# A change to a kernel

A Trainium2 kernel in raw Bass. Each change is traced through the code before it is run; then its result is given, and at the end why.

## The inputs

The reference program's inputs, by name, type and shape:

~~~text
x: float32 [8, 256, 320]
ctx_768: float32 [8, 77, 192]
L0_xattn_Wq: float32 [320, 320]
L0_xattn_Wk: float32 [192, 320]
L0_xattn_Wv: float32 [192, 320]
L0_xattn_Wq_ca: float32 [4, 320]
L0_xattn_Wk_ca: float32 [192, 320]
L0_xattn_Wv_ca: float32 [192, 320]
L0_xattn_Wout: float32 [320, 320]
L0_xattn_b_out: float32 [320]
L1_xattn_Wq: float32 [320, 320]
L1_xattn_Wk: float32 [192, 320]
L1_xattn_Wv: float32 [192, 320]
L1_xattn_Wo: float32 [320, 320]
L1_xattn_bo: float32 [320]
~~~

## The kernel

This version passes the check below. Parts that the changes do not touch are left out, as marked.

~~~python
import concourse.bass as bass
from concourse import mybir
from contextlib import ExitStack
import numpy as np
B, SQ, H = 8, 256, 320
CTX, CAD, T = 77, 192, 4
QT = SQ // 128
CK = CAD // 2
HEADS0, D0, KEYS0 = 8, 40, CTX - T
HEADS1, D1, KEYS1 = 20, 16, CTX
HG0 = [3, 3, 2]
G0 = [h * D0 for h in HG0]
CCOL = HEADS0 * CAD
NC = CCOL // 128
PAIRS = HEADS0 // 2
HT = HEADS0 * T
SCALE0, SCALE1 = float(D0) ** -0.5, float(D1) ** -0.5
CA_ROW = 96
STACK = 9
WQ0C, WOC, WQ1C = H + CA_ROW - G0[2] + HT, 384, 384
KB, XK = 220, HEADS0 * (D0 + 1) + 24
HEADS_OF_TILE = [[0, 2, 4], [1, 3, 5], [6, 7]]
STRIPS1 = [(t, s) for t in range(3) for s in range(4)]
SLOTS, LAST = B + 2, B - 1
KT0 = 3 * WQ0C
def offsets(sizes):
    return [sum(sizes[:i]) for i in range(len(sizes))]
GO0, HO0 = offsets(G0), offsets(HG0)
SMALL = {"ident": 128, "head0": 3, "head8k": 24, "head8v": 24, "head96": HEADS0, "par": 2, "bias1": 3}
def job_order():
    out = []
    def jobs(batch, name, *idx):
        out.extend((name, i, batch) for i in (idx or (0,)))
# ... lines 34 to 113 left out
JOB = job_order()
# ... lines 115 to 142 left out
def xattn_kernel(nc, t):
    f32, f32r, bf16 = mybir.dt.float32, mybir.dt.float32r, mybir.dt.bfloat16
    ALU, ACT, AX = mybir.AluOpType, mybir.ActivationFunctionType, mybir.AxisListType.X
    es = ExitStack()
    with es:
        def sb(name, shape, dt=f32):
            return es.enter_context(nc.sbuf_tensor(name, shape, dt))
        def sem(name):
            return es.enter_context(nc.semaphore(name))
        def flat(buf):
            return buf if len(buf.shape) == 2 else buf[:, :, :].rearrange("p a n -> p (a n)")
        small = sb("small", [128, sum(SMALL.values())])
# ... lines 155 to 191 left out
        u0, u1, uc = sb("u0", [128, 4, SQ]), sb("u1", [128, 5, SQ]), sb("uc", [128, PAIRS, CAD])
        rb0, rb1, rbc = sb("rb0", [128, 3, SQ]), sb("rb1", [128, 3, SQ]), sb("rbc", [128, PAIRS, CAD])
        den0, rec0 = sb("den0", [128, 16]), sb("rec0", [128, 16])
        den1, rec1 = sb("den1", [128, 40]), sb("rec1", [128, 40])
# ... lines 196 to 201 left out
        def inside(buf, at=0, n=H):
            return buf[0:CK, at:at + 2 * n].rearrange("p (j n) -> p j n", j=2)
        kp1flat = flat(kp1)
        enc = flat(u1)[0:CK, 0:2 * B * CTX].rearrange("p (j b k) -> p j b k", j=2, b=B)
        wk0, wv0, wk1 = inside(v1, 3 * PAIRS * 128), inside(flat(atu1)), inside(flat(q1), 0, WQ1C)
        ca_whole = kp1flat[0:3 * HT, 0:B * CAD]
        wkca, wvca = (inside(kp1flat, B * CAD + 2 * H * i) for i in range(2))
        wv1 = inside(flat(rb1))
        wq0t = v1[0:120, 0:3 * PAIRS * 128].rearrange("p (g n) -> p g n", g=3)
        wq0w = prob[:, 0:3 * WQ0C].rearrange("p (g n) -> p g n", g=3)
        wo0w, wq1w, wo1w = (flat(x1all)[:, a:a + n].rearrange("p (g n) -> p g n", g=3)
                            for a, n in ((0, 3 * WOC), (3 * WOC, 3 * WQ1C), (0, 3 * H)))
        kt0lo = prob[0:120, KT0:KT0 + 3 * B * KEYS0].rearrange("p (b g k) -> p b g k", g=3, b=B)
        sel_whole = flat(uc)[:, 0:6 * KEYS1]
        k2bd, v2bd = u0, atu0
        v2whi = flat(at1hi).rearrange("p (a n) -> p a n", a=2)
        v2wlo = flat(at0lo).rearrange("p (a n) -> p a n", a=2)
        spare = flat(xkeys)
        vz, onez = spare[0:KEYS1, 0:HEADS1 * 32], spare[0:KEYS1, HEADS1 * 32:HEADS1 * 32 + 64]
        whole, rden = u0[:, 0:3, :], flat(uc).rearrange("p (k q) -> p k q", q=SQ)
        lasthi, lastlo = at0hi, at0lo
        bank = [es.enter_context(nc.psum_tensor(f"bank{i}", [128, 512], f32)) for i in range(8)]
        def dram(name, shape):
            return nc.dram_tensor(name, shape, f32, kind="Internal").ap()
# ... lines 226 to 229 left out
        r0_d, r1_d, rc_d = dram("rec0_scratch", (2, 4 * SQ)), dram("rec1_scratch", (4, 5 * SQ)), dram("recc_scratch", (2, PAIRS * CAD))
        full = [sem(f"bank{i}_full") for i in range(8)]
        free = [sem(f"bank{i}_drained") for i in range(8)]
        enc_in, wk0_in, wv0_in, wkca_in, wk1_in, wv1_in, wq0t_in = (
            sem(n) for n in ("enc_loaded", "wk0_loaded", "wv0_loaded", "wkca_loaded", "wk1_loaded", "wv1_loaded", "wq0t_loaded"))
        wq0_in, wq1_in, wo0_in, wo1_in = (sem(n) for n in ("wq0_loaded", "wq1_loaded", "wo0_loaded", "wo1_loaded"))
        ca_in, small_in, sel_in, expand_in = (sem(n) for n in ("ca_loaded", "small_loaded", "sel_loaded", "expand_loaded"))
        whi_ready, wlo_ready, sel_ready = sem("weights_high_ready"), sem("weights_low_ready"), sem("sel_ready")
        ca_hi, ca_split = sem("ca_high"), sem("ca_split")
        khi_ready, k2v2_masked = sem("k0_high_ready"), sem("k2_v2_masked")
        v2whi_ready = sem("v2w_high_ready")
        pool_init, dve_init, k_st, v2w_st = sem("pool_buffers_initialised"), sem("dve_buffers_initialised"), sem("k0_stored"), sem("v2w_stored")
# ... lines 242 to 250 left out
        rb0_in, rb1_in, rbc_in = (sem(n) for n in ("rb0_spread", "rb1_spread", "rbc_spread"))
        at0_ready, u0_st, u1_st = (sem(n) for n in ("at0_normalised", "u0_stored", "u1_stored"))
        at0hi_ready, at0lo_ready, at1hi_ready, at1lo_ready = (sem(n) for n in ("at0hi_ready", "at0lo_ready", "at1hi_ready", "at1lo_ready"))
        at1_step = sem("at1_normalised")
        v2w_in, hsc_ready = sem("v2w_loaded"), sem("hsc_ready")
        xlo_step, x1lo_step, at1lo_step, at0lo_zero = (sem(n) for n in ("xlo_step", "x1lo_step", "at1lo_step", "at0lo_zeroed"))
        soft2, e2_ready, p2_ready = sem("soft2_step"), sem("e2_ready"), sem("p2_ready")
        m_rounded, m_split = sem("negm1_rounded"), sem("negm1_split")
        vz_clear, vz_ready = sem("vz_cleared"), sem("vz_ready")
        lasthi_ready, lastlo_ready = sem("last_high_ready"), sem("last_low_ready")
        ex_hi, out_st = sem("expanded_high"), sem("out_stored")
        def is_full(eng, name, i, batch):
            n = JOB[name, i, batch]
            eng.wait_ge(full[n % 8], n // 8 + 1)
        def drained(eng, name, batch, *idx):
            for i in idx:
                n = JOB[name, i, batch]
                eng.wait_ge(free[n % 8], n // 8 + 1)
        def ps_of(name, i, batch):
            return bank[JOB[name, i, batch] % 8]
        def free_of(name, i, batch):
            return free[JOB[name, i, batch] % 8]
        def full_of(name, i, batch):
            return full[JOB[name, i, batch] % 8]
        block = es.enter_context(nc.Block())
        @block.sync
        def _(sp):
            def load_xt(b):
                sp.dma_start(xt[b % 2][:, :, :], t["xt"][b]).then_inc(xt_in, 16)
            def load_xkeys(b):
                sp.dma_start(flat(xkeys), t["xkeys"][b]).then_inc(xkeys_in, 16)
            def load_k0s(b):
                sp.dma_start(k0s[b % 2][0:2 * D0, :, :].bitcast(f32).rearrange("p (h g) k -> p h (g k)", g=3),
                             k_d.rearrange("(h d) v b n -> (d v) b h n", d=D0)[:, b]).then_inc(k0s_in[b % 2], 16)
                sp.dma_start(k0s[b % 2][2 * D0:3 * D0, :, :].bitcast(f32).rearrange("p (h g) k -> p h (g k)", g=3),
                             klo_d.rearrange("(h d) b n -> d b h n", d=D0)[:, b]).then_inc(k0s_in[b % 2], 16)
            def weight(dst, name, done):
                sp.dma_start(dst, t[name].rearrange("(j p) n -> p j n", p=CK)).then_inc(done, 16)
            sp.dma_start(enc.rearrange("p j b k -> p j (b k)"), t["enc"].rearrange("(j p) n -> p j n", p=CK)).then_inc(enc_in, 16)
            weight(wk0, "wk0", wk0_in)
            load_xt(0)
            sp.dma_start(wq0w, t["wq0"]).then_inc(wq0_in, 16)
            sp.dma_start(small[:, :], t["small"]).then_inc(small_in, 16)
            sp.dma_start(ca_whole, t["ca"]).then_inc(ca_in, 16)
            weight(wv0, "wv0", wv0_in)
            weight(wkca, "wkca", wkca_in)
            weight(wvca, "wvca", wkca_in)
            sp.dma_start(wo0w, t["wo0"]).then_inc(wo0_in, 16)
            sp.dma_start(wq0t, t["wq0t"]).then_inc(wq0t_in, 16)
            drained(sp, "K0", 0, *range(6))
            for dst, part in ((k_d[:, 0], kt0hi[:, :, :, :].bitcast(f32)), (k_d[:, 1], kt0hi[:, :, :, :].bitcast(f32)), (klo_d, kt0lo)):
                sp.dma_start(dst.rearrange("r b n -> r (b n)"), part.rearrange("p b g k -> p (b g k)")).then_inc(k_st, 16)
            for i in range(SLOTS):
                b, c, d, e = i, i - 1, i - 2, i - 3
                s1, s2, s3, s4 = b < B, 0 <= c < B, 0 <= d < B, 0 <= e < B
                def load_rows1():
                    sp.wait_ge(u1_st, 64 * (d + 1))
                    if d:
                        sp.wait_ge(at1lo_ready, d)
                    rows = u1_d.rearrange("s j d q -> (s j d) q")
                    sp.dma_start(atu1[:, 0:2, :], rows[0:256].rearrange("(a p) q -> p a q", p=128)).then_inc(at1u_in, 16)
                    for odd in range(2):
                        sp.dma_start(atu1[64 * odd:64 * odd + 64, 2, :], rows[256:320]).then_inc(at1u_in, 16)
                def spread_reciprocals1():
                    sp.wait_ge(rec1_st, 16 * (d + 1))
                    if d:
                        sp.wait_ge(at1hi_ready, d)
                    heads = r1_d.rearrange("s (j q) -> (s j) q", q=SQ)
                    for k in range(2):
                        sp.dma_start(rb1[:, k, :], heads[8 * k:8 * k + 8].unsqueeze(1).to_broadcast([8, D1, SQ])).then_inc(rb1_in, 16)
                    for odd in range(2):
                        sp.dma_start(rb1[64 * odd:64 * odd + 64, 2, :], heads[16:20].unsqueeze(1).to_broadcast([4, D1, SQ])).then_inc(rb1_in, 16)
                def gather_channel(n):
                    drained(sp, "CU", n, 0, 1)
                    sp.dma_start(denc[:, :], uc[D0:128:64, :, :]).then_inc(denc_in, 16)
                def store_out(n):
                    drained(sp, *(("OUT", n, 0, 1) if n < LAST else ("OUL", n, 0, 1, 2)))
                    sp.dma_start(t["out"][n], x1[n % 3]).then_inc(out_st, 16)
                def load_v2w(n):
                    sp.dma_start(wo0[96:128, :, 2, :].bitcast(f32), v_d[n]).then_inc(v2w_in, 16)
                def store_channel_reciprocals(n):
                    sp.wait_ge(recc_ready, n + 1)
                    sp.dma_start(rc_d.rearrange("e n -> (e n)").rearrange("(p n) -> p n", p=128), recc[:, :]).then_inc(recc_st, 16)
                def spread_channel_reciprocals(n):
                    sp.wait_ge(recc_st, 16 * (n + 1))
                    for odd in range(2):
                        sp.dma_start(rbc[64 * odd:64 * odd + 48, :, :].rearrange("p a c -> p (a c)"),
                                     rc_d[odd].unsqueeze(0).to_broadcast([48, PAIRS * CAD])).then_inc(rbc_in, 16)
                if s2 and s1:
# ... lines 340 to 360 left out
                def gather_layer1():
                    drained(sp, "PV1", d, 0, 1, 2)
                    sp.dma_start(den1[:, :], u1[D1:128:32, :, :]).then_inc(den1_in, 16)
# ... lines 364 to 369 left out
                if i == 0:
# ... lines 371 to 375 left out
                    sp.dma_start(wq1w, t["wq1"]).then_inc(wq1_in, 16)
                    sp.dma_start(flat(expand), t["expand"]).then_inc(expand_in, 16)
                if s3 and not s4:
                    gather_layer1()
# ... lines 380 to 434 left out
                    if b == LAST:
                        store_out(e)
                if d == LAST:
                    store_out(d)
            sp.wait_ge(out_st, 16 * B)
        @block.tensor
        def _(pe):
            mm, tr = nc.tensor.matmul, nc.tensor.transpose
            opened = [0]
            def use(name, i, batch):
                n = JOB[name, i, batch]
                assert n == opened[0], (name, i, batch)
                opened[0] += 1
                if n >= 8:
                    pe.wait_ge(free[n % 8], n // 8)
                return bank[n % 8]
            def products(out, whi, wlo, hi, lo, cols):
                for k in range(2):
                    mm(out, whi[:, k, cols], hi[:, k, :], start=k == 0, stop=False)
                    mm(out, whi[:, k, cols], lo[:, k, :], start=False, stop=False)
                    mm(out, wlo[:, k, cols], hi[:, k, :], start=False, stop=False)
                mm(out, whi[:, 2, cols], hi[:, 2, :], start=False, stop=False)
                return mm(out, wlo[:, 2, cols], hi[:, 2, :], start=False, stop=True)
            def setup_k0():
                pe.wait_ge(enc_in, 16)
                pe.wait_ge(wk0_in, 16)
                for i in range(6):
                    g, half = divmod(i, 2)
                    ps = use("K0", i, 0)
                    for j in range(2):
                        last = mm(ps[0:G0[g], 0:4 * KEYS0], wk0[:, j, GO0[g]:GO0[g] + G0[g]],
                                  enc[:, j, 4 * half:4 * half + 4, 0:KEYS0], start=j == 0, stop=j == 1)
                    last.then_inc(full_of("K0", i, 0), 1)
            def setup_k1():
                pe.wait_ge(wk1_in, 16)
                for i in range(6):
                    m, half = divmod(i, 2)
                    ps = use("K1", i, 0)
                    for j in range(2):
                        last = mm(ps[:, 0:4 * KEYS1], wk1[:, j, 128 * m:128 * m + 128], enc[:, j, 4 * half:4 * half + 4, :], start=j == 0, stop=j == 1)
                    last.then_inc(full_of("K1", i, 0), 1)
            def setup_v(name, w, keys, first, last_):
                for b in range(first, last_):
                    ps = use(name, b, 0)
                    for j in range(2):
                        last = mm(ps[0:keys, 0:H], enc[:, j, b, 0:keys], w[:, j, :], start=j == 0, stop=j == 1)
                    last.then_inc(full_of(name, b, 0), 1)
            def setup_ca():
                pe.wait_ge(wkca_in, 32)
                for i, w in enumerate((wkca, wvca)):
                    ps = use("CA", i, 0)
                    for g in range(3):
                        for j in range(2):
                            last = mm(ps[0:G0[g], g * B * T:(g + 1) * B * T], w[:, j, GO0[g]:GO0[g] + G0[g]],
                                      enc[:, j, :, KEYS0:CTX], start=j == 0, stop=j == 1)
                    last.then_inc(full_of("CA", i, 0), 1)
            def setup_ca_products():
# ... lines 492 to 508 left out
            for i in range(SLOTS):
                b, c, d, f = i, i - 1, i - 2, i - 3
                s1, s2, s3, s4 = b < B, 0 <= c < B, 0 <= d < B, 0 <= f < B
                def layer1_scores(first, last_):
                    jobs = [(use("SC1", j, d), j) + STRIPS1[j] for j in range(first, last_)]
                    heads = 2 if first < 8 else 1
                    for e in range(heads):
                        for ps, j, t_, s in jobs:
                            r = slice(32 * s, 32 * s + 32)
                            mm(ps[0:KEYS1, e * SQ:(e + 1) * SQ], kp1[r, d, (2 * t_ + e) * KEYS1:(2 * t_ + e + 1) * KEYS1], q1[r, t_, :], start=True, stop=False)
                        for ps, j, t_, s in jobs:
                            last = mm(ps[0:KEYS1, e * SQ:(e + 1) * SQ], sel[32 * s:32 * s + 12, 2 * t_ + e, :], mt1[32 * s:32 * s + 12, :],
                                      start=False, stop=True)
                            if e == heads - 1:
                                last.then_inc(full_of("SC1", j, d), 1)
                def ca_maxima(first, last_):
                    for j in range(first, last_):
                        ps = use("CS", j, b)
                        for e in range(2):
                            k = (2 * j + e) * 128
                            last = mm(ps[:, e * SQ:(e + 1) * SQ], cast[0:96, k:k + 128], gst[0:96, :], start=True, stop=True)
                        last.then_inc(full_of("CS", j, b), 1)
                def output_projection(k, f):
                    pe.wait_ge(at1hi_ready, f + 1)
                    pe.wait_ge(at1lo_ready, f + 1)
                    ps = use("OUT", k, f)
                    if k == 0:
                        for m in range(2):
                            last = products(ps[:, m * SQ:(m + 1) * SQ], wo1hi, wo1lo, at1hi, at1lo, slice(128 * m, 128 * m + 128))
                    else:
                        last = products(ps[0:64, 0:SQ], wo1hi, wo1lo, at1hi, at1lo, slice(256, 320))
                    last.then_inc(full_of("OUT", k, f), 1)
                def channel_products():
                    pe.wait_ge(hsc_ready, c + 1)
                    if c == 0:
                        drained(pe, "WK2", 0, 0, 1)
                    ps = use("S2", 0, c)
                    for half in range(2):
                        for p in range(PAIRS):
                            last = mm(ps[0:96, half * HT:(half + 1) * HT], uc[:, p, half * 96:(half + 1) * 96], wk2[:, p, c * HT:(c + 1) * HT],
                                      start=p == 0, stop=p == PAIRS - 1)
                    last.then_inc(full_of("S2", 0, c), 1)
                def expansion():
                    pe.wait_ge(p2_ready, c + 1)
                    if c == 0:
                        pe.wait_ge(expand_in, 16)
                    ps = use("EX", 0, c)
                    for half in range(2):
                        last = mm(ps[0:HT, 0:SQ], p2[:, half * HEADS0:(half + 1) * HEADS0, :].rearrange("p h t -> p (h t)"),
                                  expand[:, half, :], start=half == 0, stop=half == 1)
                    last.then_inc(full_of("EX", 0, c), 1)
                def output_projection_0():
                    if c == 0:
                        pe.wait_ge(whi_ready, 4)
                        pe.wait_ge(wlo_ready, 4)
                    pe.wait_ge(at0hi_ready, c + 1)
                    pe.wait_ge(at0lo_ready, c + 1)
                    pe.wait_ge(v2w_in, 16 * (c + 1))
                    outs = [use("O", m, c)[:, 0:SQ] for m in range(3)]
                    for m in range(3):
                        cols = slice(128 * m, 128 * m + 128)
                        for k in range(2):
                            mm(outs[m], wo0hi[0:120, k, cols], at0hi[0:120, k, :], start=k == 0, stop=False)
                            mm(outs[m], wo0hi[0:120, k, cols], at0lo[0:120, k, :], start=False, stop=False)
                            mm(outs[m], wo0lo[0:120, k, cols], at0hi[0:120, k, :], start=False, stop=False)
                    drained(pe, "EX", c, 0)
                    for m in range(3):
                        cols = slice(128 * m, 128 * m + 128)
                        mm(outs[m], wo0hi[:, 2, cols], at0hi[:, 2, :], start=False, stop=False)
                        mm(outs[m], wo0hi[:, 2, cols], at0lo[:, 2, :], start=False, stop=False)
                        mm(outs[m], wo0lo[:, 2, cols], at0hi[:, 2, :], start=False, stop=True).then_inc(full_of("O", m, c), 1)
                if d == LAST - 1:
                    output_projection(0, f)
                if i == 0:
                    setup_k0()
                    pe.wait_ge(whi_ready, 1)
                    pe.wait_ge(wlo_ready, 1)
                if s1:
                    pe.wait_ge(xhi_ready, b + 1)
                    pe.wait_ge(xlo_ready, b + 1)
                    ps = use("Q", 0, b)
                    for g in range(2):
                        last = products(ps[0:120, g * SQ:(g + 1) * SQ], wq0hi, wq0lo, xhi, xlo, slice(GO0[g], GO0[g] + 120))
                    last.then_inc(full_of("Q", 0, b), 1)
                if s3:
                    pe.wait_ge(m_split, d + 1)
                    ps = use("M1", 0, d)
                    for q in range(QT):
                        last = tr(ps[:, q * 128:(q + 1) * 128], negm1[:, q, :], ident[:, :])
                    last.then_inc(full_of("M1", 0, d), 1)
                if s2 and not s1:
                    channel_products()
                if s1:
                    ps = use("Q", 1, b)
                    products(ps[:, 0:SQ], wq0hi, wq0lo, xhi, xlo, slice(240, 368)).then_inc(full_of("Q", 1, b), 1)
                if i == 0:
                    pe.wait_ge(wv0_in, 16)
                    setup_v("V0", wv0, KEYS0, 0, 3)
                if i == 1:
# ... lines 608 to 615 left out
                def last_values(k):
                    drained(pe, "SC1", d, *range(4 * k, 4 * k + 4))
                    if k == 0:
                        pe.wait_ge(vz_ready, 1)
                    for name in ("DN", "PVD"):
                        ps = use(name, k, d)
                        for h2 in range(2):
                            for s in range(4):
                                h = 8 * k + 2 * (s if k < 2 else s % 2) + h2
                                w = onez[:, 32 * h2:32 * h2 + 32] if name == "DN" else vz[:, 32 * h:32 * h + 32]
                                last = mm(ps[32 * s:32 * s + 32, 0:SQ], w, p1[:, h, :], start=h2 == 0, stop=h2 == 1)
                        last.then_inc(full_of(name, k, d), 1)
# ... lines 628 to 644 left out
                if s1:
                    pe.wait_ge(q0hi_ready, b + 1)
                    pe.wait_ge(kbd0_ready, b + 1)
                    for j in range(3):
                        ps = use("SM", j, b)
                        for q, g in (((j, 0), (j, 1)) if j < 2 else ((0, 2), (1, 2))):
                            n, k = (KB, KB * g) if j < 2 else (146, 146 * q)
                            last = mm(ps[:, k:k + n], q0hi[0:G0[g], g, q * 128:(q + 1) * 128], kbd0[0:G0[g], KB * g:KB * g + n], start=True, stop=True)
                        last.then_inc(full_of("SM", j, b), 1)
                if i == 0:
# ... lines 655 to 659 left out
                def layer1_values(k):
                    drained(pe, "SC1", d, *range((9, 11, 12)[k]))
                    ps = use("PV1", k, d)
                    for a in range(2 if k < 2 else 1):
                        for s in range(4):
                            h = 5 * s + 2 * k + a
                            at = (d * HEADS1 + h) * 17
                            last = mm(ps[32 * s:32 * s + 32, a * SQ:(a + 1) * SQ], v1[0:KEYS1, at:at + 32], p1[:, h, :], start=True, stop=True)
                    last.then_inc(full_of("PV1", k, d), 1)
                if s3 and d < LAST:
# ... lines 670 to 696 left out
                if d == LAST:
# ... lines 698 to 706 left out
                    for m, (out, cols) in enumerate(outs):
                        mm(out, wo1hi[:, 2, cols], lasthi[:, 2, :], start=False, stop=False)
                        mm(out, wo1lo[:, 2, cols], lasthi[:, 2, :], start=False, stop=True).then_inc(full_of("OUL", m, d), 1)
                if s1:
                    pe.wait_ge(q0s_in, 48 * (b + 1))
                    pe.wait_ge(k0s_in[b % 2], 32 * (b // 2 + 1))
                    for j in range(4):
                        ps = use("SC0", j, b)
                        for e in range(2):
                            g, h = divmod(2 * j + e, 3)
                            last = mm(ps[0:KEYS0, e * SQ:(e + 1) * SQ], k0s[b % 2][0:121, 3 * h + g, :], q0s[:, 3 * h + g, :], start=True, stop=True)
                        last.then_inc(full_of("SC0", j, b), 1)
                    pe.wait_ge(mtc_in, 16 * (b + 1))
                    for k in range(3):
                        for q in range(QT):
                            ps = use("CT", 2 * k + q, b)
                            mm(ps[:, :], gst[:, q * 128:(q + 1) * 128], cast[:, k * 512:(k + 1) * 512], start=True, stop=True)\
                                .then_inc(full_of("CT", 2 * k + q, b), 1)
                    for k in range(2):
# ... lines 726 to 730 left out
                        for a in range(2):
                            for e in range(2):
                                h = 2 * (2 * k + a) + e
                                at = (b * HEADS0 + h) * 41
                                last = mm(ps[64 * e:64 * e + 64, a * SQ:(a + 1) * SQ], v0[:, at:at + 64], p0[:, h, :], start=True, stop=True)
                        last.then_inc(full_of("PV0", k, b), 1)
                def channel_values(j):
                    drained(pe, "CT", b, *(range(4), range(4, 6))[j])
                    ps = use("CU", j, b)
                    for e in range(2):
                        for k in range(QT):
                            for odd in range(2):
                                h = 4 * j + 2 * e + odd
                                last = mm(ps[64 * odd:64 * odd + 64, e * CAD:(e + 1) * CAD], xkeys[:, k, (D0 + 1) * h:(D0 + 1) * h + 64],
                                          pc[:, k, h * CAD:(h + 1) * CAD], start=k == 0, stop=k == QT - 1)
                    last.then_inc(full_of("CU", j, b), 1)
# ... lines 747 to 763 left out
                if s2:
# ... lines 765 to 767 left out
                    for q in range(QT):
                        banks = [use("SM1", 4 * q + s, c) for s in range(4)]
                        for t_, s in STRIPS1:
                            r = slice(32 * s, 32 * s + 32)
                            n = 2 * KEYS1 if t_ < 2 else KEYS1
                            last = mm(banks[s][:, t_ * 154:t_ * 154 + n], q1[r, t_, q * 128:(q + 1) * 128], kp1[r, c, 2 * t_ * KEYS1:2 * t_ * KEYS1 + n], start=True, stop=True)
                            if t_ == 2:
                                last.then_inc(full_of("SM1", 4 * q + s, c), 1)
                if b < LAST:
                    channel_values(1)
        @block.scalar
        def _(act):
            def copy(out, in_):
                return nc.scalar.activation(out, in_, ACT.Copy)
            def split_x(b):
                act.wait_ge(xt_in, 16 * (b + 1))
                copy(flat(xhi), flat(xt[b % 2])).then_inc(xhi_ready, 1)
            def layer1_exp(d):
                for j in range(12):
                    h, n = (2 * j, 2) if j < 8 else (8 + j, 1)
                    is_full(act, "SC1", j, d)
                    nc.scalar.activation(p1[:, h:h + n, :].rearrange("p h q -> p (h q)"), ps_of("SC1", j, d)[0:KEYS1, 0:n * SQ], ACT.Exp, scale=SCALE1)\
                        .then_inc(free_of("SC1", j, d), 1)
            split_x(0)
            act.wait_ge(wq0_in, 16)
            copy(flat(wq0hi), wq0w.rearrange("p g n -> p (g n)")).then_inc(whi_ready, 1)
            act.wait_ge(dve_init, 1)
            for i in range(6):
                g, half = divmod(i, 2)
                is_full(act, "K0", i, 0)
                copy(kt0hi[0:G0[g], 4 * half:4 * half + 4, g, :], ps_of("K0", i, 0)[0:G0[g], 0:4 * KEYS0].rearrange("p (b k) -> p b k", b=4))\
                    .then_inc(khi_ready, 1)
            for i in range(SLOTS):
                b, c, d, f = i, i - 1, i - 2, i - 3
                s1, s2, s3, s4 = b < B, 0 <= c < B, 0 <= d < B, 0 <= f < B
                if s1:
                    is_full(act, "Q", 0, b)
                    copy(q0hi[0:120, 0:2, :].rearrange("p g q -> p (g q)"), ps_of("Q", 0, b)[0:120, :]).then_inc(q0hi_ready, 1)
                    is_full(act, "Q", 1, b)
                    ps = ps_of("Q", 1, b)
                    copy(gst[0:HT, :], ps[CA_ROW:CA_ROW + HT, 0:SQ]).then_inc(g_hi, 1)
                    copy(q0hi[0:G0[2], 2, :], ps[0:G0[2], 0:SQ]).then_inc(q0hi2_ready, 1)
                    act.wait_ge(g_hi, b + 1)
                    copy(gst[2 * HT:3 * HT, :], gst[0:HT, :].bitcast(f32)).then_inc(g_copied, 1)
                if i == 0:
                    act.wait_ge(wo0_in, 16)
                    copy(wo0hi, wo0w).then_inc(whi_ready, 1)
                    for k in range(B):
                        is_full(act, "V0", k, 0)
                        copy(v0[:, 328 * k:328 * k + 328].rearrange("p (h d) -> p h d", d=41)[:, :, 0:D0],
                             ps_of("V0", k, 0)[0:KEYS0, 0:H].rearrange("p (h d) -> p h d", d=D0)).then_inc(free_of("V0", k, 0), 1)
                    for half in range(2):
                        is_full(act, "WK2", half, 0)
# ... lines 821 to 831 left out
                def copy_rows():
                    act.wait_ge(at0_ready, c + 1)
                    copy(at0hi[0:120, 0:2, :], atu0[0:120, 0:2, :])
                    copy(at0hi[0:80, 2, :], atu0[0:80, 2, :]).then_inc(at0hi_ready, 1)
                def exp2():
                    drained(act, "S2", c, 0)
                    nc.scalar.activation(e2[:, :, :], sh2[:, :, :], ACT.Exp, scale=SCALE0).then_inc(e2_ready, 1)
# ... lines 839 to 845 left out
                def copy_values(k):
                    n = 2 if k < 2 else 1
                    is_full(act, "PV1", k, d)
                    copy(u1[:, 2 * k:2 * k + n, :].rearrange("p a q -> p (a q)"), ps_of("PV1", k, d)[:, 0:n * SQ]).then_inc(free_of("PV1", k, d), 1)
# ... lines 850 to 875 left out
                    def channel_exp(k):
                        for q in range(QT):
                            j = 2 * k + q
                            is_full(act, "CT", j, b)
                            nc.scalar.activation(pc[:, q, k * 512:(k + 1) * 512], ps_of("CT", j, b)[:, :], ACT.Exp, scale=SCALE0)\
                                .then_inc(free_of("CT", j, b), 1)
# ... lines 882 to 890 left out
                def copy_channel():
                    for j in range(2):
                        is_full(act, "CU", j, b)
                        copy(uc[:, 2 * j:2 * j + 2, :].rearrange("p a c -> p (a c)"), ps_of("CU", j, b)[:, 0:2 * CAD]).then_inc(free_of("CU", j, b), 1)
                if b == LAST:
                    drained(act, "S2", c, 0)
                    copy_channel()
                if s2:
                    is_full(act, "Q1", 0, c)
                    copy(q1[:, 0:2, :].rearrange("p a q -> p (a q)"), ps_of("Q1", 0, c)[:, :]).then_inc(free_of("Q1", 0, c), 1)
                    is_full(act, "Q1", 1, c)
                    copy(q1[:, 2, :], ps_of("Q1", 1, c)[:, 0:SQ]).then_inc(free_of("Q1", 1, c), 1)
                if i and b + 1 < B:
                    split_x(b + 1)
                if b < LAST:
                    if c >= 0:
                        drained(act, "S2", c, 0)
                    else:
                        act.wait_ge(sel_ready, 1)
                    copy_channel()
                if i == 0:
                    act.wait_ge(wq1_in, 16)
                    copy(flat(wq1hi), wq1w.rearrange("p g n -> p (g n)")).then_inc(whi_ready, 1)
                    act.wait_ge(wo1_in, 16)
                    copy(flat(wo1hi), wo1w.rearrange("p g n -> p (g n)")).then_inc(whi_ready, 1)
        @block.vector
        def _(dve):
            tt, cp = nc.vector.tensor_tensor, nc.vector.tensor_copy
            def reduce_max_neg(out, in_):
                return nc.vector.tensor_reduce(out=out, in_=in_, axis=AX, op=ALU.max, negate=True)
            nc.vector.memset(rbc[:, :, :].rearrange("p a c -> p (a c)"), 1.0)
            nc.vector.memset(gst[96:97, :].bitcast(f32), 1.0)
            nc.vector.memset(negm1[:, :, :], 0.0)
            nc.vector.memset(q0hi[64:120, 2, :].bitcast(f32), 0.0)
            nc.vector.memset(q0lo[64:120, 2, :].bitcast(f32), 0.0)
            nc.vector.memset(at0hi[64:96, 2, :].bitcast(f32), 1.0)
            nc.vector.memset(kt0hi[64:120, :, 2, :].bitcast(f32), 0.0)
            nc.vector.memset(kt0lo[64:120, :, 2, :], 0.0)
            nc.vector.memset(negm0[:, :, :, :], 0.0)
            for buf in k0s:
                last = nc.vector.memset(buf[96:128, :, :].bitcast(f32), 1.0)
            last.then_inc(dve_init, 1)
            dve.wait_ge(whi_ready, 1)
            tt(flat(wq0lo), wq0w.rearrange("p g n -> p (g n)"), flat(wq0hi).bitcast(f32), ALU.subtract).then_inc(wlo_ready, 1)
            for i in range(6):
                g, half = divmod(i, 2)
                dve.wait_ge(khi_ready, i + 1)
                tt(kt0lo[0:G0[g], 4 * half:4 * half + 4, g, :], ps_of("K0", i, 0)[0:G0[g], 0:4 * KEYS0].rearrange("p (b k) -> p b k", b=4),
                   kt0hi[0:G0[g], 4 * half:4 * half + 4, g, :].bitcast(f32), ALU.subtract).then_inc(free_of("K0", i, 0), 1)
            def mask_ca(i, mask, dst):
                is_full(dve, "CA", i, 0)
                for g in range(3):
                    r = G0[g]
                    last = tt(dst[0:r, g, :].rearrange("p (b h t) -> p b h t", b=B, h=HEADS0),
                              ps_of("CA", i, 0)[0:r, g * B * T:(g + 1) * B * T].rearrange("p (b t) -> p b t", t=T).unsqueeze(2).to_broadcast([r, B, HEADS0, T]),
                              mask[0:r, g, :].unsqueeze(1).unsqueeze(3).to_broadcast([r, B, HEADS0, T]), ALU.mult)
                last.then_inc(free_of("CA", i, 0), 1)
            for i in range(SLOTS):
                b, c, d, f = i, i - 1, i - 2, i - 3
                s1, s2, s3, s4 = b < B, 0 <= c < B, 0 <= d < B, 0 <= f < B
                def ca_maxima(*idx):
                    for j in idx:
                        is_full(dve, "CS", j, b)
                        reduce_max_neg(negmc[:, 2 * j:2 * j + 2], ps_of("CS", j, b)[:, :].rearrange("p (e k) -> p e k", e=2))\
                            .then_inc(free_of("CS", j, b), 1)
                def layer1_maxima(q):
                    for s in range(4):
                        is_full(dve, "SM1", 4 * q + s, c)
                        reduce_max_neg(negm1[:, q, 32 * s:32 * s + 5], ps_of("SM1", 4 * q + s, c)[:, 0:5 * KEYS1].rearrange("p (h k) -> p h k", k=KEYS1))\
                            .then_inc(free_of("SM1", 4 * q + s, c), 1)
                def layer1_out(k, f):
                    drained(dve, "O", f, 0, 1, 2)
                    is_full(dve, "OUT", k, f)
                    for m in (0, 1) if k == 0 else (2,):
                        r = 128 if m < 2 else 64
                        last = nc.vector.scalar_tensor_tensor(out=x1[f % 3][0:r, m, :], in0=ps_of("OUT", k, f)[0:r, (m % 2) * SQ:(m % 2 + 1) * SQ],
                                                              scalar=bias1[0:r, m:m + 1], in1=x1[f % 3][0:r, m, :], op0=ALU.add, op1=ALU.add)
                    last.then_inc(free_of("OUT", k, f), 1)
                def layer0_rows():
                    dve.wait_ge(at0u_in, 48 * (c + 1))
                    dve.wait_ge(rb0_in, 48 * (c + 1))
                    tt(atu0[0:120, 0:2, :], atu0[0:120, 0:2, :], rb0[0:120, 0:2, :], ALU.mult)
                    tt(atu0[0:80, 2, :], atu0[0:80, 2, :], rb0[0:80, 2, :], ALU.mult).then_inc(at0_ready, 1)
                def channel_reciprocals(n):
                    dve.wait_ge(denc_in, 16 * (n + 1))
                    nc.vector.reciprocal(recc[:, :], denc[:, :]).then_inc(recc_ready, 1)
                def layer1_reciprocals():
                    dve.wait_ge(den1_in, 16 * (d + 1))
                    nc.vector.reciprocal(rec1[:, :], den1[:, :]).then_inc(rec1_ready, 1)
                def layer1_rows(n):
                    dve.wait_ge(at1u_in, 48 * (n + 1))
                    dve.wait_ge(rb1_in, 64 * (n + 1))
                    tt(flat(atu1), flat(atu1), flat(rb1), ALU.mult).then_inc(at1_step, 1)
                    dve.wait_ge(at1_step, n + 1)
                    cp(flat(at1hi), flat(atu1)).then_inc(at1hi_ready, 1)
                def layer0_reciprocals():
                    dve.wait_ge(den0_in, 16 * (b + 1))
                    nc.vector.reciprocal(rec0[:, :], den0[:, :]).then_inc(rec0_ready, 1)
                if s3:
                    is_full(dve, "M1", 0, d)
# ... lines 991 to 1023 left out
                if s2 and s1:
                    dve.wait_ge(rbc_in, 32 * (c + 1))
                    tt(flat(uc), flat(uc), flat(rbc), ALU.mult).then_inc(hsc_ready, 1)
                if i == 0:
                    mask_ca(0, head8k, k2bd)
# ... lines 1029 to 1033 left out
                if s2:
                    is_full(dve, "S2", 0, c)
                    s2t = ps_of("S2", 0, c)[0:96, 0:2 * HT].rearrange("p (h t) -> p h t", t=T)
                    nc.vector.reduce_max(mx2[:, :], s2t, AX).then_inc(soft2, 1)
                    dve.wait_ge(soft2, 3 * c + 1)
                    tt(sh2[:, :, :], s2t, mx2[:, :].unsqueeze(2).to_broadcast([96, 2 * HEADS0, T]), ALU.subtract).then_inc(free_of("S2", 0, c), 1)
                if d == LAST - 1:
                    layer1_out(0, f)
                if s2:
                    dve.wait_ge(e2_ready, c + 1)
                    nc.vector.reduce_sum(sum2[:, :], e2[:, :, :], AX).then_inc(soft2, 1)
                    dve.wait_ge(soft2, 3 * c + 2)
                    nc.vector.reciprocal(rc2[:, :], sum2[:, :]).then_inc(soft2, 1)
                    dve.wait_ge(soft2, 3 * c + 3)
                    tt(p2[:, :, :], e2[:, :, :], rc2[:, :].unsqueeze(2).to_broadcast([96, 2 * HEADS0, T]), ALU.mult).then_inc(p2_ready, 1)
                if s4 and s1:
                    layer1_out(0, f)
                if i == 0:
# ... lines 1052 to 1055 left out
                    dve.wait_ge(sel_in, 16)
                    cp(flat(sel), sel_whole).then_inc(sel_ready, 1)
                if i == 1:
                    for k in range(6):
                        m, half = divmod(k, 2)
                        is_full(dve, "K1", k, 0)
                        for e in range(2 if m < 2 else 1):
                            last = nc.vector.tensor_scalar(kp1[:, 4 * half:4 * half + 4, (2 * m + e) * KEYS1:(2 * m + e + 1) * KEYS1],
                                                           ps_of("K1", k, 0)[:, 0:4 * KEYS1].rearrange("p (b k) -> p b k", k=KEYS1),
                                                           par[:, e:e + 1], None, ALU.mult)
# ... lines 1066 to 1074 left out
                if s2:
# ... lines 1076 to 1080 left out
                    drained(dve, "O", c, 0, 1, 2)
                    cp(flat(x1hi), flat(x1[c % 3])).then_inc(x1hi_ready, 1)
                if d == LAST - 1:
                    layer1_reciprocals()
# ... lines 1085 to 1091 left out
                if d == LAST:
                    for k in range(3):
                        is_full(dve, "DN", k, d)
                        nc.vector.reciprocal(rden[:, k, :], ps_of("DN", k, d)[:, 0:SQ]).then_inc(free_of("DN", k, d), 1)
                        drained(dve, "DN", d, k)
                        is_full(dve, "PVD", k, d)
                        tt(whole[:, k, :], ps_of("PVD", k, d)[:, 0:SQ], rden[:, k, :], ALU.mult).then_inc(free_of("PVD", k, d), 1)
                if d == LAST:
# ... lines 1100 to 1102 left out
                    for m, r in enumerate((128, 128, 64)):
                        is_full(dve, "OUL", m, d)
                        nc.vector.scalar_tensor_tensor(out=x1[d % 3][0:r, m, :], in0=ps_of("OUL", m, d)[0:r, 0:SQ], scalar=bias1[0:r, m:m + 1],
                                                       in1=x1[d % 3][0:r, m, :], op0=ALU.add, op1=ALU.add).then_inc(free_of("OUL", m, d), 1)
                if b < LAST:
# ... lines 1108 to 1117 left out
        def _(pool):
# ... lines 1119 to 1121 left out
            def split_x(b):
                pool.wait_ge(xhi_ready, b + 1)
                tt(flat(xlo), flat(xt[b % 2])[:, 0:2 * SQ], flat(xhi)[:, 0:2 * SQ].bitcast(f32), ALU.subtract).then_inc(xlo_step, 1)
                pool.wait_ge(xlo_step, b + 1)
                tt(xhi[64:128, 2, :], xt[b % 2][64:128, 2, :], xhi[64:128, 2, :].bitcast(f32), ALU.subtract).then_inc(xlo_ready, 1)
                pool.wait_ge(xlo_ready, b + 1)
            def build_cast(b):
                tt(cast[0:96, :].rearrange("p (h c) -> p h c", c=CAD), ca[:, b, :].bitcast(f32).unsqueeze(1).to_broadcast([96, HEADS0, CAD]),
                   head96[0:96, :].unsqueeze(2).to_broadcast([96, HEADS0, CAD]), ALU.mult).then_inc(cast_ready, 1)
            def build_kbd0(b):
                for g in range(3):
                    r, h = G0[g], HG0[g]
                    last = tt(kbd0[0:r, KB * g:KB * g + h * KEYS0].rearrange("p (h k) -> p h k", k=KEYS0),
                              kt0hi[0:r, b, g, :].bitcast(f32).unsqueeze(1).to_broadcast([r, h, KEYS0]),
                              head0[0:r, 0:h].unsqueeze(2).to_broadcast([r, h, KEYS0]), ALU.mult)
                last.then_inc(kbd0_ready, 1)
            def split_weight(hi, lo, whole, loaded, n):
                pool.wait_ge(loaded, 16)
                pool.wait_ge(whi_ready, n)
                tt(lo, whole, hi.bitcast(f32), ALU.subtract).then_inc(wlo_ready, 1)
            split_x(0)
            pool.wait_ge(ca_in, 16)
            caf = ca[:, :, :].rearrange("p b c -> p (b c)")
            nc.gpsimd.tensor_copy(caf, ca_whole).then_inc(ca_hi, 1)
            pool.wait_ge(ca_hi, 1)
            tt(caf[64:96, :], ca_whole[64:96, :], caf[64:96, :].bitcast(f32), ALU.subtract).then_inc(ca_split, 1)
            pool.wait_ge(ca_split, 1)
            pool.wait_ge(small_in, 16)
            build_cast(0)
            pool.wait_ge(khi_ready, 6)
            build_kbd0(0)
            split_weight(wo0hi, wo0lo, wo0w, wo0_in, 2)
            for i in range(SLOTS):
                c, f = i - 1, i - 3
                b, d, s2 = i, i - 2, 0 <= c < B
                if i == 1:
                    drained(pool, "WK2", 0, 0, 1)
                    nc.gpsimd.memset(v1[0:KEYS1, 0:B * HEADS1 * 17].rearrange("p (a d) -> p a d", d=17)[:, :, 16:17], 1.0)
                    nc.gpsimd.memset(v1[0:KEYS1, B * HEADS1 * 17:], 0.0).then_inc(pool_init, 1)
                    pool.wait_ge(pool_init, 2)
                    pool.wait_ge(v2w_st, 32)
                    nc.gpsimd.memset(at0lo[64:96, 2, :].bitcast(f32), 0.0).then_inc(at0lo_zero, 1)
                    pool.wait_ge(at0lo_zero, 1)
                    split_weight(wq1hi[:, :, :], wq1lo[:, :, :], wq1w, wq1_in, 3)
                    split_weight(wo1hi[:, :, :], wo1lo[:, :, :], wo1w, wo1_in, 4)
                if f == LAST - 1:
                    for k in range(2):
                        pool.wait_ge(lasthi_ready, k + 1)
                        tt(lastlo[:, k, :], whole[:, k, :], lasthi[:, k, :].bitcast(f32), ALU.subtract).then_inc(lastlo_ready, 1)
                    pool.wait_ge(lastlo_ready, 2)
                    pool.wait_ge(lasthi_ready, 3)
                    tt(lasthi[64:128, 2, :], whole[64:128, 2, :], lasthi[64:128, 2, :].bitcast(f32), ALU.subtract).then_inc(lastlo_ready, 1)
                if i == B:
                    is_full(pool, "CU", 0, LAST)
# ... lines 1176 to 1185 left out
                    pool.wait_ge(rbc_in, 32 * (c + 1))
                    tt(flat(uc), flat(uc), flat(rbc), ALU.mult).then_inc(hsc_ready, 1)
                if s2:
                    pool.wait_ge(at0hi_ready, c + 1)
# ... lines 1190 to 1196 left out
                if s2:
                    pool.wait_ge(x1hi_ready, c + 1)
                    tt(flat(x1lo), flat(x1[c % 3])[:, 0:2 * SQ], flat(x1hi)[:, 0:2 * SQ].bitcast(f32), ALU.subtract).then_inc(x1lo_step, 1)
                    pool.wait_ge(x1lo_step, c + 1)
                    tt(x1hi[64:128, 2, :], x1[c % 3][64:128, 2, :], x1hi[64:128, 2, :].bitcast(f32), ALU.subtract).then_inc(x1lo_ready, 1)
# ... lines 1202 to 1205 left out
                if 0 <= d < LAST:
                    pool.wait_ge(at1hi_ready, d + 1)
                    tt(flat(at1lo), flat(atu1)[:, 0:2 * SQ], flat(at1hi)[:, 0:2 * SQ].bitcast(f32), ALU.subtract).then_inc(at1lo_step, 1)
                    pool.wait_ge(at1lo_step, d + 1)
                    tt(at1hi[64:128, 2, :], atu1[64:128, 2, :], at1hi[64:128, 2, :].bitcast(f32), ALU.subtract).then_inc(at1lo_ready, 1)
# ... lines 1211 to 1213 left out
_OUT = (B, 128, 3, SQ)
def kernel(**inputs):
# ... lines 1216 to 1219 left out
    def tiles(w, sizes, double):
        out = np.zeros((128, len(sizes), w.shape[1]), np.float32)
        for g, o in enumerate(offsets(sizes)):
            out[0:sizes[g], g] = w[o:o + sizes[g]]
        if double:
            out[64:128, 2] = out[0:64, 2]
        return out
# ... lines 1227 to 1263 left out
    for name, v in arrays.items():
        feed["in_" + name] = np.ascontiguousarray(v, dtype=np.float32)
        t[name] = nc.dram_tensor("in_" + name, v.shape, f32, kind="ExternalInput").ap()
    t["out"] = nc.dram_tensor("out_t", _OUT, f32, kind="ExternalOutput").ap()
# ... lines 1268 to 1272 left out
~~~

## The check

Each version is built for the chip and then run in the instruction-level simulator with its race detector on. The run must end, and the outputs must be finite and agree with the reference within bounds. A version can fail by a data race, a semaphore race, a deadlock, NaN or inf, wrong values, a read of memory that it has not written, or a refusal by the build. The simulator fills memory that was never written with NaN and refuses most reads of bytes that still belong to an earlier tile. The race detector takes semaphore waits and drains, with what follows from them, as order. Queue order serves between TensorE's matmuls and transposes, except in the row-tile case below; on another engine it does not order a compute instruction's write after an earlier compute instruction's read, whatever the distance. It also counts as data races, when nothing orders them, two engines on one PSUM bank and 32-partition quadrant, reads included; two matmuls from different row tiles of one tiling mode into one bank and quadrant; and two Pool instructions in which different Q7 cores both read or both write the same 16 partitions, the cores being counted from each operand's start partition. A wait on an engine's compute instruction covers its earlier compute instructions. Most reads of SBUF or PSUM bytes last written under another tensor's name are refused, padding included.

## Change 1, to the kernel above

~~~diff
--- before.py
+++ after.py
@@ -272,6 +272,7 @@
             return free[JOB[name, i, batch] % 8]
         def full_of(name, i, batch):
             return full[JOB[name, i, batch] % 8]
+        ones_ready = sem("ones_ready")
         block = es.enter_context(nc.Block())
         @block.sync
         def _(sp):
@@ -286,8 +287,13 @@
                              klo_d.rearrange("(h d) b n -> d b h n", d=D0)[:, b]).then_inc(k0s_in[b % 2], 16)
             def weight(dst, name, done):
                 sp.dma_start(dst, t[name].rearrange("(j p) n -> p j n", p=CK)).then_inc(done, 16)
-            sp.dma_start(enc.rearrange("p j b k -> p j (b k)"), t["enc"].rearrange("(j p) n -> p j n", p=CK)).then_inc(enc_in, 16)
+            def load_enc(half):
+                n = 4 * CTX
+                sp.dma_start(enc[:, :, 4 * half:4 * half + 4, :].rearrange("p j b k -> p j (b k)"),
+                             t["enc"].rearrange("(j p) n -> p j n", p=CK)[:, :, n * half:n * half + n]).then_inc(enc_in, 16)
             weight(wk0, "wk0", wk0_in)
+            load_enc(0)
+            load_enc(1)
             load_xt(0)
             sp.dma_start(wq0w, t["wq0"]).then_inc(wq0_in, 16)
             sp.dma_start(small[:, :], t["small"]).then_inc(small_in, 16)
@@ -456,10 +462,11 @@
                 mm(out, whi[:, 2, cols], hi[:, 2, :], start=False, stop=False)
                 return mm(out, wlo[:, 2, cols], hi[:, 2, :], start=False, stop=True)
             def setup_k0():
-                pe.wait_ge(enc_in, 16)
                 pe.wait_ge(wk0_in, 16)
                 for i in range(6):
-                    g, half = divmod(i, 2)
+                    half, g = divmod(i, 3)
+                    if g == 0:
+                        pe.wait_ge(enc_in, 16 * (half + 1))
                     ps = use("K0", i, 0)
                     for j in range(2):
                         last = mm(ps[0:G0[g], 0:4 * KEYS0], wk0[:, j, GO0[g]:GO0[g] + G0[g]],
@@ -580,6 +587,9 @@
                 if d == LAST - 1:
                     output_projection(0, f)
                 if i == 0:
+                    pe.wait_ge(ones_ready, 1)
+                    for _ in range(5):
+                        mm(bank[7][:, 0:SQ], flat(rbc)[:, 0:128], flat(rbc)[:, 0:SQ], start=True, stop=True)
                     setup_k0()
                     pe.wait_ge(whi_ready, 1)
                     pe.wait_ge(wlo_ready, 1)
@@ -793,7 +803,7 @@
             copy(flat(wq0hi), wq0w.rearrange("p g n -> p (g n)")).then_inc(whi_ready, 1)
             act.wait_ge(dve_init, 1)
             for i in range(6):
-                g, half = divmod(i, 2)
+                half, g = divmod(i, 3)
                 is_full(act, "K0", i, 0)
                 copy(kt0hi[0:G0[g], 4 * half:4 * half + 4, g, :], ps_of("K0", i, 0)[0:G0[g], 0:4 * KEYS0].rearrange("p (b k) -> p b k", b=4))\
                     .then_inc(khi_ready, 1)
@@ -918,7 +928,7 @@
             tt, cp = nc.vector.tensor_tensor, nc.vector.tensor_copy
             def reduce_max_neg(out, in_):
                 return nc.vector.tensor_reduce(out=out, in_=in_, axis=AX, op=ALU.max, negate=True)
-            nc.vector.memset(rbc[:, :, :].rearrange("p a c -> p (a c)"), 1.0)
+            nc.vector.memset(rbc[:, :, :].rearrange("p a c -> p (a c)"), 1.0).then_inc(ones_ready, 1)
             nc.vector.memset(gst[96:97, :].bitcast(f32), 1.0)
             nc.vector.memset(negm1[:, :, :], 0.0)
             nc.vector.memset(q0hi[64:120, 2, :].bitcast(f32), 0.0)
@@ -933,7 +943,7 @@
             dve.wait_ge(whi_ready, 1)
             tt(flat(wq0lo), wq0w.rearrange("p g n -> p (g n)"), flat(wq0hi).bitcast(f32), ALU.subtract).then_inc(wlo_ready, 1)
             for i in range(6):
-                g, half = divmod(i, 2)
+                half, g = divmod(i, 3)
                 dve.wait_ge(khi_ready, i + 1)
                 tt(kt0lo[0:G0[g], 4 * half:4 * half + 4, g, :], ps_of("K0", i, 0)[0:G0[g], 0:4 * KEYS0].rearrange("p (b k) -> p b k", b=4),
                    kt0hi[0:G0[g], 4 * half:4 * half + 4, g, :].bitcast(f32), ALU.subtract).then_inc(free_of("K0", i, 0), 1)
@@ -1148,7 +1158,7 @@
             pool.wait_ge(ca_split, 1)
             pool.wait_ge(small_in, 16)
             build_cast(0)
-            pool.wait_ge(khi_ready, 6)
+            pool.wait_ge(khi_ready, 3)
             build_kbd0(0)
             split_weight(wo0hi, wo0lo, wo0w, wo0_in, 2)
             for i in range(SLOTS):
~~~

### Trace

1. Hunks in order.
- New semaphore `ones_ready`.
- SP: the single `enc` load becomes `load_enc(0)` and `load_enc(1)`, after `wk0`. Each covers four batches and increments `enc_in` by 16.
- PE `setup_k0`: `half, g = divmod(i, 3)`, with a wait of `16 * (half + 1)` on `enc_in` at g == 0.
- PE at i == 0: wait on `ones_ready`, then five matmuls of `rbc` into `bank[7][:, 0:SQ]`.
- ACT: the K0 copy loop uses the new (half, g).
- DVE: the first memset of `rbc` increments `ones_ready`.
- DVE: the K0 subtract loop uses the new (half, g).
- Pool: the wait before `build_kbd0(0)` drops from `khi_ready` 6 to 3.

2. `ones_ready`. One increment, on the memset of `rbc`, and one wait for 1 on PE. DVE waits for nothing before that memset, so no cycle forms. One more semaphore on the printed list is small growth. Closed.

3. Shapes of the new loads. `enc` is `[96, 2, 8, 77]`, a view of `u1`. The slice `4 * half:4 * half + 4` makes (b k) a contiguous run of 308 elements. The DRAM side is `(j p) n -> p j n`, n from 0 to 308 and from 308 to 616, also `[96, 2, 308]`. Shapes agree and together the halves cover all 616 columns. The two destinations are disjoint, so there is no write overlap.

4. Index remap in the K0 loops. Before: i = 0..5 gave (g, half) = (0,0),(0,1),(1,0),(1,1),(2,0),(2,1). After: (half, g) = (0,0),(0,1),(0,2),(1,0),(1,1),(1,2). PE, ACT and DVE all use the new form. At i = 2, PE writes `ps[0:80, 0:4*KEYS0]` of batches 0..3, ACT copies `G0[2]` = 80 rows to `kt0hi[.., 0:4, 2, :]`, and DVE subtracts the same region. At i = 5 it is batches 4..7 and g = 2. The job number is still that of ("K0", i, 0), so banks, full counts and free counts do not move. `4*KEYS0` = 292 columns fit one bank. SP still drains all six before it stores. Closed.

5. ACT against DVE on a K0 bank. DVE waits for `khi_ready` i + 1, which ACT's copy i raises on completion, so DVE reads bank i after ACT's read of it. ACT moves to bank i + 1 meanwhile. No common bank.

6. Pool's `khi_ready` 3. `build_kbd0(0)` reads `kt0hi[0:r, 0, g, :]` for g = 0, 1, 2, all batch 0. Do three copies supply it? Copies 0, 1, 2 now write g = 0, 1, 2 for batches 0..3. The rows read are 120, 120, 80, exactly those written. In the old order only g 0 and part of g 1 would have been ready; with the remap the three suffice. Later copies write batches 4..7, other bytes. Later builds in the loop are partly left out; the first to need batches 4..7 belongs to b = 4. The Q copies and ACT's later work on products for batch 0 come after its six K0 copies, so any chain from such a product through ACT covers them. Closed as far as printed.

7. Warm-up operands. `flat(rbc)` is `[128, 768]` float32, all 128 partitions written by the memset. Stationary `[128, 128]`, moving `[128, 256]`, output `[128, 256]` float32 in PSUM: legal, within one bank. PE waits for the memset. The next writers of `rbc` are the SP spreads, which wait for `recc_st`, behind `recc_ready`, `denc_in` and the drained CU banks; CU comes from later PE instructions, and a wait on an engine's compute instruction covers its earlier compute instructions. The write after read is ordered.

8. Bank 7. Does another engine touch it then? The first reader of bank 7 waits for `full[7]` to reach 1, which only job 7 raises. The warm-ups raise nothing, so counts hold. Job 7 comes later on PE; queue order serves between TensorE instructions, and the warm-ups use the full 128 rows, not a small row tile. Each warm-up has `start=True`, and the Trainium skill's PSUM page says such a matmul clears the bits and overwrites; job 7's own first matmul, as with every printed group, opens with a start. No value leaks. Closed.

9. `enc_in`. SP issues:
`weight(wk0, "wk0", wk0_in)`, `load_enc(0)`, `load_enc(1)`, `load_xt(0)`.
Nothing waits between the two `load_enc` calls. Both end with `.then_inc(enc_in, 16)`. PE's first trip, i = 0, has g == 0 and half == 0: `pe.wait_ge(enc_in, 16)`. At i = 3, half == 1: wait for 32.
Can 16 be met without half 0 having landed? Both DMAs are in flight together. The Trainium skill's page "DMA: Bandwidth & Descriptors" says that each participating engine posts its own +1, that completion is not FIFO per issuing engine, and that with two DMAs in flight on one semaphore the wait for the first can pass because the second's early completions fill the count. So 16 can consist of, say, 12 from half 0 and 4 from half 1. The matmul at i = 0 reads `enc[:, j, 0:4, 0:KEYS0]` while some of half 0 has not landed.

10. Does another wait cover it? The preceding `wk0_in` wait concerns a different DMA and says nothing of `enc`. `ones_ready` is from DVE. SP issues both loads without needing PE, so PE's wait cannot hold the second load back. Nothing closes the step: the wait for 16 can be met by increments of either load.

11. Comparison with other shared semaphores. `wkca_in` has two loads, and PE waits for 32, the total. `k0s_in` has two per parity and PE waits for 32 per use. `at1u_in` has three and the wait is 48 per batch. `xt_in` 16 for batch 0 is waited for on ACT before its K0 copies, and SP's `drained(sp, "K0", ...)` stands before the slot loop, so a later load there comes after it. Those waits ask for a total; the new 16 asks for part of a total in flight.

12. The wait for 32 at i = 3 is the full total, so later `enc` readers (V0, V1, CA, K1) are covered.

13. Weighing. The remap, Pool's smaller count, the warm-ups and bank 7 all close. What remains is the wait for `enc_in` 16 with two unordered 16-increments outstanding. It is present on every schedule, since both loads are issued with no wait between, and it is the first new thing PE meets. It is foremost a wait that different increments can meet; the unordered read of half 0 follows from it. The forecast is a semaphore race.

Verdict before the run: it fails with a semaphore race (chance of passing: 8 in 100).

### Result

The version failed with a semaphore race.

~~~text
SemaphoreRace: PE (I-589) waits for semaphore $116 enc_loaded >= 16, which can be met by SP (I-53) (incremented it to 16) and also by SP (I-54) (incremented it to 32): on hardware the wait may pass after either.
~~~

## Trying a fix

Step 9 found this fault. PE's wait (I-589) for `enc_loaded` >= 16, semaphore $116, can be met by either SP load, I-53 or I-54, neither of which is ordered behind the other. Each half needs its own semaphore; an SP wait between the loads would serialize them.

~~~diff
--- before.py
+++ after.py
@@ -273,5 +273,5 @@
         def full_of(name, i, batch):
             return full[JOB[name, i, batch] % 8]
-        ones_ready = sem("ones_ready")
+        ones_ready, enc1_in = sem("ones_ready"), sem("enc1_loaded")
         block = es.enter_context(nc.Block())
         @block.sync
@@ -291,5 +291,5 @@
                 n = 4 * CTX
                 sp.dma_start(enc[:, :, 4 * half:4 * half + 4, :].rearrange("p j b k -> p j (b k)"),
-                             t["enc"].rearrange("(j p) n -> p j n", p=CK)[:, :, n * half:n * half + n]).then_inc(enc_in, 16)
+                             t["enc"].rearrange("(j p) n -> p j n", p=CK)[:, :, n * half:n * half + n]).then_inc((enc_in, enc1_in)[half], 16)
             weight(wk0, "wk0", wk0_in)
             load_enc(0)
@@ -467,5 +467,5 @@
                     half, g = divmod(i, 3)
                     if g == 0:
-                        pe.wait_ge(enc_in, 16 * (half + 1))
+                        pe.wait_ge((enc_in, enc1_in)[half], 16)
                     ps = use("K0", i, 0)
                     for j in range(2):
~~~

Each semaphore now has one increment of 16 and a PE wait for exactly that, so no other load can meet it. Both waits precede every later `enc` reader on PE, and both loads stay in flight together. One semaphore is added. The risks are a left-out wait for 32 on `enc_in`, which would deadlock, and a fault hidden in the warm-ups on bank 7 or in Pool's smaller `khi_ready` count. The printed order closes both of these, so a pass is likely. Chance of passing: 87 in 100.

The patched version passed the check.

The run confirms that the patch cures the fault under the check; the patched version was not run on a chip. Both loads stay in flight together and no order is added beyond the change. The forecast says "The printed order closes both of these", but the later `build_kbd0` calls and the path to the `rbc` spreads rest partly on left-out lines. The remap, warm-ups and smaller `khi_ready` count were not tested alone.

## Why change 1 failed

The rule that decides the case is in the message, and the Trainium skill's DMA page gives the same one: each of up to 16 engines posts its own +1, so two DMAs in flight on one semaphore can fill a count together before the first has landed. Before the change one load fed `enc_in`, so 16 was its total. A chip can be harmed too: the DMA page reports stale partitions observed on trn2 in this pattern. This kernel's harm on a chip was not run.

The trace in hindsight. The forecast was right. Steps 9 and 10 decided it. One false step: step 13 calls the `enc_in` wait "the first new thing PE meets"; the wait on `ones_ready` and the five warm-up matmuls stand before `setup_k0()`, so PE meets those first. The verdict is unaffected. The patched version's pass settles for the checker the doubts on the remap, `khi_ready` 3, the warm-ups and bank 7. Step 6 rested partly on left-out lines for the later `build_kbd0` calls, and step 7's order for `rbc` on the left-out calls in the slot loop of `gather_channel`, `channel_reciprocals` and the helpers that store and spread the reciprocals.

To carry over. When DMAs that may be in flight together share a semaphore, as the two halves of a split load do, check every wait on it: a threshold below the sum of their increments identifies none of them. An increment that the wait does not count is safe only where it is ordered after the wait or after the increments that the wait counts.
